# A change to a kernel

A Trainium2 kernel in raw Bass. Each change is traced through the code before it is run; then its result is given, and at the end why.

## The inputs

The reference program's inputs, by name, type and shape:

~~~text
x: float32 [4, 1024, 256]
ctx_1024: float32 [4, 154, 256]
fside_BxSxS2_0: float32 [4, 1024, 154]
L0_attn_cons_vec: float32 [16]
L0_attn_Wq: float32 [256, 256]
L0_attn_bq: float32 [256]
L0_attn_Wk: float32 [256, 256]
L0_attn_bk: float32 [256]
L0_attn_Wv: float32 [256, 256]
L0_attn_bv: float32 [256]
L0_attn_cg_W: float32 [256, 16]
L0_attn_cg_b: float32 [16]
L0_attn_am_W: float32 [16, 16]
L0_attn_am_b: float32 [16]
L0_attn_ca_Win: float32 [256, 768]
L0_attn_ca_bin: float32 [768]
L0_attn_ca_Wout: float32 [256, 256]
L0_attn_ca_bout: float32 [256]
L0_attn_mc_Win: float32 [256, 768]
L0_attn_mc_bin: float32 [768]
L0_attn_mc_Wout: float32 [256, 256]
L0_attn_mc_bout: float32 [256]
L0_attn_Wo: float32 [256, 256]
L0_attn_bo: float32 [256]
L0_xattn_Wq: float32 [256, 256]
L0_xattn_bq: float32 [256]
L0_xattn_Wk: float32 [256, 256]
L0_xattn_bk: float32 [256]
L0_xattn_Wv: float32 [256, 256]
L0_xattn_bv: float32 [256]
L0_xattn_Wo: float32 [256, 256]
L0_xattn_bo: float32 [256]
L0_xattn_distance_scaling: float32 []
L0_ffn_gate_w: float32 [256, 8]
L0_ffn_w_gate: float32 [8, 256, 512]
L0_ffn_w_up: float32 [8, 256, 512]
L0_ffn_w_down: float32 [8, 512, 256]
L0_ffn_ws_gate: float32 [256, 512]
L0_ffn_ws_up: float32 [256, 512]
L0_ffn_ws_down: float32 [512, 256]
~~~

## The kernel

This version passes the check below. Parts that the changes do not touch are left out, as marked.

~~~python
from collections import namedtuple
from contextlib import ExitStack
import concourse.bass as bass
from concourse import mybir
F32 = mybir.dt.float32
FR = mybir.dt.float32r
U32 = mybir.dt.uint32
I32 = mybir.dt.int32
BF = mybir.dt.bfloat16
ALU = mybir.AluOpType
ACT = mybir.ActivationFunctionType
AX = mybir.AxisListType
P = 128
B = 4
S = 1024
H = 256
KH = H // P
TOK = B * S
CH = 512
NT = CH // P
CPB = S // CH
NCH = TOK // CH
# ... lines 23 to 36 left out
NE = 8
# ... lines 38 to 60 left out
def identity_phase(nc, ident):
    with ExitStack() as stack:
        k = Kit(nc, stack, "id")
        ones = k.sem("ones")
# ... lines 65 to 67 left out
        def _(dve):
            dve.memset(ident[:], 1.0).then_inc(ones, 1)
        @block.gpsimd
        def _(pool):
            pool.wait_ge(ones, 1)
# ... lines 73 to 75 left out
def input_projections(nc, A, scr, ident, first, first_in):
    with ExitStack() as stack:
        k = Kit(nc, stack, "in")
        Q0, K0, G0, CQ, CK, V0, CV = (n * H for n in range(7))
        NW = 7 * H
        raw, wa, wb = k.sb("raw", [P, KH, NW]), k.sb("wa", [P, KH, NW], FR), k.sb("wb", [P, KH, NW], FR)
# ... lines 82 to 99 left out
        cg_done, wa_done, w_done, am_done, v_set, cons_set, g_ps, g_done = (
            k.sem(n) for n in ("cg_done", "wa_done", "w_done", "am_done", "v_set", "cons_set", "g_ps", "g_done"))
# ... lines 102 to 124 left out
        def _(sp):
            for src, col in ((A["L0_attn_Wq"], Q0), (A["L0_attn_Wk"], K0), (A["L0_attn_Wv"], V0)):
                sp.dma_start(raw[:, :, col:col + H], src.rearrange("(k p) n -> p k n", p=P)).then_inc(w_in, 16)
            ca = A["L0_attn_ca_Win"].rearrange("(k p) n -> p k n", p=P)
            sp.dma_start(raw[:, :, CQ:CQ + 2 * H], ca[:, :, 0:2 * H]).then_inc(w_in, 16)
            sp.dma_start(raw[:, :, CV:CV + H], ca[:, :, 2 * H:3 * H]).then_inc(w_in, 16)
# ... lines 131 to 166 left out
        def _(pool):
# ... lines 168 to 176 left out
            with pool.Fori(0, B) as b:
                for hf in range(CPB):
                    i = 2 * b + hf
                    for s in range(NS):
                        pool.wait_ge(a_done, NS * i + s + 1)
                        pool.tensor_tensor(ab[:, s % 4, 1], t[:, s % 4], ab[:, s % 4, 0], ALU.subtract).then_inc(b_done, 1)
        @block.tensor
        def _(pe):
# ... lines 185 to 196 left out
            def chunk(i, hf, more):
                pe.wait_ge(xb_done, i + 2)
                la, lb = halves(xa[:, hf]), halves(xb[:, hf])
                for n in range(NB):
# ... lines 201 to 209 left out
                    if kinds[n] == "v":
                        tok = slice((n - NB + NT) * P, (n - NB + NT + 1) * P)
                        mm3(pe, pso[:, n % 2], [x[:, tok] for x in la], [x[:, tok] for x in lb],
                            halves(wa, slice(V0, V0 + 2 * H)), halves(wb, slice(V0, V0 + 2 * H))).then_inc(mm_done, 1)
                    else:
                        w = slice(wcol[n], wcol[n] + P)
                        mm3(pe, pso[:, n % 2], halves(wa, w), halves(wb, w), la, lb).then_inc(mm_done, 1)
            turn(0)
            pe.wait_ge(w_done, 1)
# ... lines 219 to 265 left out
        def _(dve):
# ... lines 267 to 269 left out
            for kh in range(KH):
                dve.tensor_copy(raw[:, kh, G0:G0 + H].rearrange("p (h d) -> p h d", h=NH),
# ... lines 272 to 277 left out
            dve.tensor_copy(wa[:], raw[:]).then_inc(wa_done, 1)
            dve.wait_ge(wa_done, 1)
            dve.tensor_tensor(wb[:], raw[:], wa[:].bitcast(F32), ALU.subtract).then_inc(w_done, 1)
# ... lines 281 to 283 left out
            def take(i, slot):
                dve.wait_ge(xa_done, i + 1)
                dve.tensor_tensor(xb[:, slot], psx[:], xa[:, slot].bitcast(F32), ALU.subtract).then_inc(xb_done, 1)
# ... lines 287 to 324 left out
NTILE = 2 * TOK // SLOTS + NE - 1
# ... lines 326 to 329 left out
BT = 2
SHARED = TOK // (BT * P)
def expert_matrices(A, e):
    if e == NE:
# ... lines 334 to 337 left out
    for dst, name, r, part in ((q, "q", 0, 0), (k, "k", 0, 0), (q, "q", 1, 0), (k, "k", 1, 1)):
# ... lines 339 to 349 left out
def attend_narrow(nc, scr, A, side, first, first_in, pair, pair_in):
    with ExitStack() as stack:
# ... lines 352 to 434 left out
        def _(pool):
# ... lines 436 to 442 left out
            pieces = [(e, m) for e in range(NE + 1) for m in range(3)]
# ... lines 444 to 452 left out
            for n, (e, m) in enumerate(pieces):
# ... lines 454 to 458 left out
                pool.tensor_tensor(pair[:, n % 2, 1], wraw[:, n % 2], pair[:, n % 2, 0].bitcast(F32), ALU.subtract)\
                    .then_inc(lo_done, 1)
                pool.wait_ge(lo_done, n + 1)
                pool.dma_start(scr["ws"][e * P:(e + 1) * P, :, m * PIECE:(m + 1) * PIECE], pair[:, n % 2].bitcast(F32))\
# ... lines 463 to 587 left out
def wide_attentions(nc, A, scr, ident, pair, pair_in, context, context_in):
    with ExitStack() as stack:
# ... lines 590 to 599 left out
        ONES = 32
# ... lines 601 to 613 left out
        ones = k.sb("ones", [P, ONES])
# ... lines 615 to 701 left out
        raw = ab[:].rearrange("p r a n -> p (r a n)")
        def raw_weights(ncols):
            return raw[:, 0:KH * ncols].rearrange("p (k n) -> p k n", k=KH)
# ... lines 705 to 943 left out
        def _(pool):
            def split_weights(done, src, first, kh):
# ... lines 946 to 948 left out
                pool.tensor_tensor(w[:, 1, kh, part], src[:, kh, part], w[:, 0, kh, part].bitcast(F32), ALU.subtract).then_inc(w_lo, 1)
# ... lines 950 to 973 left out
            for x in range(END):
# ... lines 975 to 999 left out
                for kind, what, c, n in at(x - 2):
                    i = number(kind, c)
                    u = buffers(kind, c)
                    if what == "mix":
                        pool.wait_ge(za_done, KH * i + n + 1)
                        pool.tensor_tensor(u.zb[:, n], u.a[:, n], u.za[:, n].bitcast(F32), ALU.subtract).then_inc(zb_done, 1)
# ... lines 1006 to 1009 left out
        def _(pe):
# ... lines 1011 to 1060 left out
            def glue(kind, what, c, n):
# ... lines 1062 to 1067 left out
                if what == "sums":
                    for j in range(HP):
                        pe.wait_ge(sum_done[j], (KC - 1) * (c + 1))
                    for j in range(HP):
                        last = pe.matmul(dst[j * ONES:(j + 1) * ONES], ones[:], sums[:, c % CPB, j], start=True, stop=True)
# ... lines 1073 to 1210 left out
        def _(dve):
# ... lines 1212 to 1231 left out
            def answer(kind, what, c, n):
# ... lines 1233 to 1252 left out
                elif what == "query":
# ... lines 1254 to 1256 left out
                    dve.scalar_tensor_tensor(out=b.ab[:, q % ABR, 1], in0=src, scalar=by, in1=b.ab[:, q % ABR, 0],
                                             op0=ALU.add, op1=ALU.subtract).then_inc(pg_free, 1)
# ... lines 1259 to 1275 left out
                elif what == "turn":
                    dve.wait_ge(xa_done, KH * c + n + 1)
                    xa, xb = turned(c)
                    dve.tensor_tensor(xb[:, n], src, xa[:, n].bitcast(F32), ALU.subtract).then_inc(pg_free, 1)
# ... lines 1280 to 1285 left out
            def reciprocals(i):
# ... lines 1287 to 1293 left out
                dve.tensor_tensor(recip[:, 1], rden[:], recip[:, 0], ALU.subtract).then_inc(recip_lo, 1)
# ... lines 1295 to 1298 left out
            dve.memset(ones[:], 1.0).then_inc(ones_set, 1)
# ... lines 1300 to 1305 left out
            for x in range(END):
# ... lines 1307 to 1316 left out
                for kind, what, c, n in at(x - 2):
                    if what == "wide":
# ... lines 1319 to 1321 left out
                        dve.tensor_tensor(u.cnb[:, n], u.c64[:, n], u.cna[:, n].bitcast(F32), ALU.subtract).then_inc(cnb_done, 1)
# ... lines 1323 to 1331 left out
                if x == NSTEP:
# ... lines 1333 to 1335 left out
                    dve.tensor_tensor(selflo[:, 0:NSELF], flat[:, 0:NSELF], selfhi[:, 0:NSELF], ALU.subtract).then_inc(self_lo, 1)
                if x in prepared:
                    reciprocals(number(*prepared[x]))
def load_context(eng, A, tiles, loaded, n):
    ctx, raw, kbias, vbias, scaling = tiles
    if n == 0:
        eng.dma_start(ctx[:], A["ctx_1024"].rearrange("b (c e) h -> e (b c) h", c=2)).then_inc(loaded[0], 16)
    if n in (1, 2):
        eng.dma_start(raw[:, :, (n - 1) * H:n * H], A["L0_xattn_" + ("Wk", "Wv")[n - 1]].rearrange("(k p) n -> p k n", p=P))\
# ... lines 1345 to 1352 left out
def context_projections(nc, A, scr, ident, dist, distF, distT, tiles, loaded, queries, queries_in, keys, identF):
    with ExitStack() as stack:
# ... lines 1355 to 1357 left out
        ctx, raw, kbias, vbias, scaling = tiles
        ctx_in, w_in, small_in = loaded
        wa, wb = k.sb("wa", [P, KH, 2 * H], FR), k.sb("wb", [P, KH, 2 * H], FR)
# ... lines 1361 to 1367 left out
        names = ("zeroed", "ones_set", "wa_done", "w_done", "s_chain", "ln_done", "scaled", "px_ready", "xa_done",
                 "xb_done", "k_ready", "t_done", "a_done", "b_done", "v_ready", "v_done", "pd_ready", "pd_act", "pd_dve",
                 "stored", "rounded")
        (zeroed, ones_set, wa_done, w_done, s_chain, ln_done, scaled, px_ready, xa_done, xb_done, k_ready, t_done, a_done,
# ... lines 1372 to 1395 left out
        def _(pool):
# ... lines 1397 to 1406 left out
            for s in range(len(k_units)):
                pool.wait_ge(a_done, s + 1)
                pool.tensor_tensor(ab[:, s, 1], t[:, s], ab[:, s, 0], ALU.subtract).then_inc(b_done, 1)
# ... lines 1410 to 1414 left out
        def _(pe):
# ... lines 1416 to 1423 left out
            pe.wait_ge(w_done, 1)
            for n, (j, u) in enumerate(k_units):
# ... lines 1426 to 1428 left out
                mm3(pe, po[:, n % 2, 0:HB * EP].rearrange("p (e n) -> p e n", n=EP), halves(wa, w), halves(wb, w),
                    halves(xa, blocks), halves(xb, blocks)).then_inc(k_ready, 1)
            for n in range(NE_):
# ... lines 1432 to 1436 left out
                mm3(pe, po[0:EP, n % 2, 0:H], halves(xa, n), halves(xb, n), halves(wa, w), halves(wb, w)).then_inc(v_ready, 1)
# ... lines 1438 to 1468 left out
        def _(dve):
            dve.memset(tiny[:], 1e-9).then_inc(s_chain, 1)
            dve.wait_ge(w_in, 32)
            dve.tensor_copy(wa[:], raw[:]).then_inc(wa_done, 1)
            dve.wait_ge(wa_done, 1)
            dve.tensor_tensor(wb[:], raw[:], wa[:].bitcast(F32), ALU.subtract).then_inc(w_done, 1)
            for n, (kh, u) in enumerate(x_units):
                dve.wait_ge(xa_done, n + 1)
                blocks = slice(HB * u, HB * u + HB)
                dve.tensor_tensor(xb[:, kh, blocks, 0:E2], px[:, n % 2, :, 0:E2], xa[:, kh, blocks, 0:E2].bitcast(F32), ALU.subtract)\
# ... lines 1479 to 1506 left out
def attend_cross(nc, scr, ident, distF, distT, queries, queries_in, ks, identF):
    with ExitStack() as stack:
# ... lines 1509 to 1603 left out
        def _(pool):
# ... lines 1605 to 1607 left out
            for b in range(B):
                if b >= 2:
                    pool.wait_ge(biased_ready, NSTEP * NG * (b - 1))
                for e in range(2):
                    pool.tensor_copy(biasa[:, b % 2, e], distT[:, b, e]).then_inc(biasa_done, 1)
                    pool.wait_ge(biasa_done, 2 * b + e + 1)
                    pool.tensor_tensor(biasb[:, b % 2, e], distT[:, b, e], biasa[:, b % 2, e].bitcast(F32), ALU.subtract)\
# ... lines 1615 to 1713 left out
        def _(dve):
# ... lines 1715 to 1731 left out
            def reciprocals(b):
                dve.wait_ge(den_in, 16 * b + 16)
                dve.reciprocal(rden[:], den[:]).then_inc(recip_done, 1)
                dve.wait_ge(recip_done, b + 1)
                if b:
                    dve.wait_ge(recip_out, 32 * b)
                dve.tensor_copy(recip[:, 0].bitcast(FR), rden[:]).then_inc(recip_hi, 1)
                dve.wait_ge(recip_hi, b + 1)
                dve.tensor_tensor(recip[:, 1], rden[:], recip[:, 0], ALU.subtract).then_inc(recip_lo, 1)
            dve.memset(mneg[:], 0.0).then_inc(mneg_set, 1)
            dve.wait_ge(mneg_set, 1)
            for n in range(NM):
                unit(0, n)
            for G in range(NGRP):
                for s in range(NSTEP):
                    qh, e = divmod(s, 2)
                    done = NSTEP * G + s
                    dve.wait_ge(plain_ready, done + 1)
                    if done >= 2:
                        dve.wait_ge(pv_done, done - 1)
                    cols = slice(qh * CH, (qh + 1) * CH)
                    dve.tensor_tensor(probs[:, s % 2, PLAIN], pst[0:EP, PLAIN],
                                      distT[:, G // NG, e, cols].unsqueeze(1).broadcast_to([EP, 2, CH]), ALU.add).then_inc(add_done, 1)
                    if G + 1 < NGRP:
                        for n in range(PER * s, PER * s + PER):
                            unit(G + 1, n)
# ... lines 1758 to 1764 stand in the diff
        k = Kit(nc, stack, "ex")
        TT = TOK // P
        SH2 = SHARED - SH1
        BLOCK = BT * P
        WS = 2 * EW
        NGB = 3
        FIRST = 2 * SH1
        SECOND = FIRST + NTILE
        LAST = NTILE - 1
        ROUNDS = (NTILE - 1) // NX - 1
# ... lines 1775 to 1782 stand in the diff
        wflat = w[:].rearrange("p s a n -> p (s a n)").bitcast(FR)
        gated, hid = k.sb("gated", [P, 2, CH]), k.sb("hid", [P, 2, CH])
        ha, hb = k.sb("ha", [P, 2, CH], FR), k.sb("hb", [P, 2, CH], FR)
        early = k.sb("early", [P, BT * ASIDE, H])
        NST = 4
        PER = 2
        stats, mv = k.sb("stats", [P, NST, BT, 6]), k.sb("mv", [P, NST, BT, 2])
        std, rstd, lean, eps = k.sb("std", [P, NST, BT]), k.sb("rstd", [P, NST, BT]), k.sb("lean", [P, NST, BT]), k.sb("eps", [P, 1])
        other = k.sb("other", [P, TT, 2])
        which, until, rows_of = k.sb("which", [P, NTILE], I32), k.sb("until", [P, NE], I32), k.sb("rows_of", [P, NTILE], U32)
        lt = early[0:NE, ASIDE:ASIDE + 4].rearrange("p (n b) h -> p n (b h)", n=2)
        grid = [P, TT, NE]
        logits = early[:, ASIDE + 4].rearrange("p (t e) -> p t e", e=NE)
        with ExitStack() as passing:
            r = Kit(nc, passing, "ro")
            raw, wa, wb = r.sb("raw", [P, KH, NE]), r.sb("wa", [P, KH, NE], FR), r.sb("wb", [P, KH, NE], FR)
            rank = r.sb("rank", [P, NE])
            MOST = TOK // SLOTS
            step, number, lanes, row, spare = (r.sb("step", [P, MOST]), r.sb("number", [P, NTILE]), r.sb("lanes", [P, P]), r.sb("row", [P, 1]),
                                               r.sb("spare", [P, NTILE + 1]))
            upper, ones = r.sb("upper", [P, P]), r.sb("ones", [P, P])
            upperF, onesF = r.sb("upperF", [P, P], FR), r.sb("onesF", [P, P], FR)
            restart, plain = r.sb("restart", [P, NE, TT]), r.sb("plain", [P, NE])
            with ExitStack() as joining:
                r = Kit(nc, joining, "pc")
                obias = r.sb("obias", [P, H])
# ... lines 1809 to 1817 left out
            place, running, within = (r.sb(n, [P, NE, TT]) for n in ("place", "running", "within"))
            both = r.sb("both", [P, NE, TT], FR)
            steps = r.sb("steps", [P, NE, MOST])
            after = r.sb("after", [P, NTILE, NE])
            blocks, end, shift = r.sb("blocks", [P, NE]), r.sb("end", [P, NE]), r.sb("shift", [P, NE])
# ... lines 1823 to 1845 left out
        py = k.ps("py", [P, BT, CH])
        ring = k.ps("ring", [P, KH, CH])
        psx, psh = ring[:, 0].rearrange("p (k n) -> p k n", k=KH), ring[:, 1].rearrange("p (f n) -> p f n", f=FB)
        pl, pt = ring[0:NE, 0], ring[:, 1, 0:NT * NE].rearrange("p (t e) -> p t e", e=NE)
        counted = psx.rearrange("p k (e t) -> p k e t", e=NE)
        inverse = ring[:, 1, 0:2 * NTILE].rearrange("p (a n) -> p a n", a=2)
        g_in, shared_in, experts_in, w_in, w_ready = k.sem("g_in"), k.sem("shared_in"), k.sem("experts_in"), k.sem("w_in"), k.sem("w_ready")
        wa_done, w_done, rank_set, l_ready, l_done, t_ready, t_done, chain, less_top, exp_done = (k.sem(n) for n in (
            "wa_done", "w_done", "rank_set", "l_ready", "l_done", "t_ready", "t_done", "chain", "less_top", "exp_done"))
        tri_set, tables, plain_set, cast_done, chosen_both, c_ready, shares_done, routed = (k.sem(n) for n in (
            "tri_set", "tables", "plain_set", "cast_done", "chosen_both", "c_ready", "shares_done", "routed"))
# ... lines 1857 to 1865 left out
        y_ready, y_taken, acc_done = k.sem("y_ready"), k.sem("y_taken"), k.sem("acc_done")
# ... lines 1867 to 1871 left out
        recip_done, recip_hi, recip_lo, spread_out, cn_done, cna_done, cnb_done, projected, res_done, nstats_done = (k.sem("n_" + n) for n in (
            "recip_done", "recip_hi", "recip_lo", "spread_out", "cn_done", "cna_done", "cnb_done", "projected", "res_done", "stats_done"))
# ... lines 1874 to 1882 left out
        def unit_of(c):
            return range(c - LEAD, c - LEAD + 1) if LEAD <= c < LEAD + LED else ()
        def joined(c):
            return range(PER * (c - 1), PER * c) if c > 0 else ()
        def group_of(u):
            return range(u - MARK, u - MARK + 1) if MARK <= u < MARK + NGROUP else ()
# ... lines 1889 to 1893 left out
        def _(sp):
            def load(expert, n):
                sp.dma_start(w[:, n], scr["ws"][expert * P:(expert + 1) * P]).then_inc(w_in, 16)
            def load_rows(c):
                heads, tok = chunk(c)
                if c >= 2:
                    sp.wait_ge(cnb_done, KH * (c - 1))
                for n in range(KH):
                    part = slice(heads.start + n * NH // KH, heads.start + (n + 1) * NH // KH)
                    sp.dma_start(c64[:, c % 2, n], craw_v[part, 0:HD, tok]).then_inc(c_in[c % 2], 16)
            def load_residual(c):
                if c >= 3:
                    sp.wait_ge(x_done, NT * (c - 2))
                sp.dma_start(xt[:, c % 3], scr["x1"][c * CH:(c + 1) * CH].rearrange("(t p) h -> p t h", p=P)).then_inc(xt_in[c % 3], 16)
            def load_reciprocals(c):
                heads, tok = chunk(c)
                if c >= 2:
                    sp.wait_ge(spread_out, KH * (c - 1))
                for part in range(2):
                    sp.dma_start(rs[32 * part:32 * part + NH, c % 2].bitcast(F32), scr["rself"][part, heads, tok]).then_inc(rs_in[c % 2], 16)
            last = slice((B - 1) * NH, B * NH)
            load_rows(0)
            sp.wait_ge(rs_zero, 1)
            load_reciprocals(0)
            sp.dma_start(oraw, A["L0_xattn_Wo"].rearrange("(k p) n -> p k n", p=P)).then_inc(o_in, 16)
            sp.dma_start(obias[:], rows(A["L0_xattn_bo"])).then_inc(obias_in, 16)
            load_residual(0)
            load_rows(1)
# ... lines 1922 to 1931 stand in the diff
                    for part in range(2):
                        sp.dma_start(scr["rself"][part, last].rearrange("x (k n) -> x k n", n=P), recip[:, part]).then_inc(recip_out, 16)
                if c + 2 == CPB * (B - 1):
                    sp.wait_ge(recip_out, 32)
                if c + 2 < NCH:
# ... lines 1937 to 1942 stand in the diff
            sp.dma_start(w[:, 1], scr["ws"][0:P]).then_inc(experts_in, 16)
            sp.wait_ge(tagged, 2)
            sp.wait_ge(shares_done, 2)
            sp.dma_start(x_v[0], acc[:]).then_inc(x_out[0], 16)
            sp.wait_ge(relabelled, 2)
            sp.dma_start(x_v[1], acc[:]).then_inc(x_out[1], 16)
            sp.wait_ge(experts_in, 16)
            sp.sem_inc(w_ready, 2)
            sp.wait_ge(routed, 2)
            sp.wait_ge(y_ready, BT * SH1)
            load(1, 0)
            sp.wait_ge(w_in, 16)
            sp.sem_inc(w_ready, 1)
            for e in range(2, NE + 1):
                freed = sp.value_load(until[0:1, e - 2:e - 1], min_val=1, max_val=BT * SH1 + NTILE)
                sp.wait_ge(y_ready, freed)
                load(e, (e + 1) % 2)
                sp.wait_ge(w_in, 16 * e)
                sp.sem_inc(w_ready, 1)
            def fetch(q):
                sp.dma_start(got[:, q % NGB].rearrange("p t c h -> p t (c h)"), y_v[q]).then_inc(got_in[q % NGB], 16)
            sp.wait_ge(all_back, 1)
            for q in range(NGB):
                fetch(q)
            for q in range(NPAIR):
                if q + NGB < NPAIR:
# ... lines 1969 to 1974 left out
        def _(pool):
# ... lines 1976 to 2000 left out
            def lower_rows(c):
                for n in range(KH):
# ... lines 2003 to 2005 left out
                    pool.tensor_tensor(cnb[:, c % 2, n], c64[:, c % 2, n], cna[:, c % 2, n].bitcast(F32), ALU.subtract)\
# ... lines 2007 to 2010 left out
            for e in range(NE):
                pool.memset(rank[:, e:e + 1], float(NE - e)).then_inc(rank_set, 1)
            pool.iota(acc[:, :, H:H + 1].bitcast(I32), [[2, TT], [0, 1]], base=0, channel_multiplier=2 * TT).then_inc(tagged, 1)
            pool.iota(other[:, :, 0:1].bitcast(I32), [[2, TT], [0, 1]], base=1, channel_multiplier=2 * TT).then_inc(tagged, 1)
            pool.memset(ones[:], 1.0).then_inc(tri_set, 1)
            pool.memset(restart[:], 1.0).then_inc(tri_set, 1)
            pool.iota(step[:], [[SLOTS, MOST]], base=0, channel_multiplier=0, allow_small_or_imprecise_dtypes=True)\
                .then_inc(tables, 1)
            pool.iota(number[:], [[1, NTILE]], base=0, channel_multiplier=0, allow_small_or_imprecise_dtypes=True)\
                .then_inc(tables, 1)
            pool.wait_ge(tri_set, 2)
            pool.memset(restart[:, :, 0:1], 0.0).then_inc(tables, 1)
            pool.affine_select(out=upper[:], in_=ones[:], compare_op=ALU.is_gt, fill=0.0, base=0,
                               pattern=[[1, P]], channel_multiplier=-1).then_inc(tables, 1)
            pool.wait_ge(tables, 4)
            pool.memset(step[:, 0:1], -1.0).then_inc(tables, 1)
            pool.iota(lanes[:], [[1, P]], base=0, channel_multiplier=0, allow_small_or_imprecise_dtypes=True).then_inc(tables, 1)
            pool.iota(row[:], [[1, 1]], base=0, channel_multiplier=1, allow_small_or_imprecise_dtypes=True).then_inc(tables, 1)
            pool.iota(spare[:].rearrange("p (n m) -> p n m", m=BLANK), [[0, (NTILE + 1) // BLANK], [P, BLANK]], base=JUNK + 1,
                      channel_multiplier=1, allow_small_or_imprecise_dtypes=True).then_inc(tables, 1)
# ... lines 2031 to 2052 left out
                                        yrow[:, i % 2], None).then_inc(back[i % 2], 16)
                if i:
                    pool.wait_ge(back[(i - 1) % 2], 16 * ((i - 1) // 2 + 1))
                    pool.sem_inc(y_free, 1)
                    if i - 1 + NX < NTILE:
                        fetch(i - 1 + NX)
            pool.wait_ge(back[LAST % 2], 16 * (LAST // 2 + 1))
            pool.sem_inc(all_back, 1)
            for q in range(NPAIR):
                pool.wait_ge(got_in[q % NGB], 16 * (q // NGB + 1))
                pool.tensor_tensor(got[:, q % NGB, :, 0], got[:, q % NGB, :, 0], got[:, q % NGB, :, 1], ALU.add).then_inc(summed, 1)
            for n in range(NX):
                pool.wait_ge(rows_in[n], 16 * len(range(n, NTILE, NX)))
        @block.tensor
        def _(pe):
            def matrix(at, part, first, n, cols):
                return wflat[:, bass.ds(at + part * EW + first + n * cols, cols)]
            def ends(at, part, f):
                lo = at + part * EW + D0 + f * H
                return wflat[:, lo:lo + H]
            def spread(c):
                pe.wait_ge(rs_in[c % 2], 32 * (c // 2 + 1))
                for n in range(KH):
                    if 1 <= c <= 2:
                        pe.wait_ge(cn_done, KH * (c - 1) + n + 1)
                    if c >= 3:
                        pe.wait_ge((l_done, t_done)[n], c - 2)
                    pe.matmul(ring[:, n], sel[:, n], rs[:, c % 2], start=True, stop=True).then_inc(spread_out, 1)
            def project(c):
                pe.wait_ge(cnb_done, KH * c + KH)
                for tt in range(NT):
                    if NT * c + tt >= BT:
                        pe.wait_ge(res_done, NT * c + tt - BT + 1)
                    tok = slice(tt * P, (tt + 1) * P)
                    la, lb = [cna[:, c % 2, x, tok] for x in range(KH)], [cnb[:, c % 2, x, tok] for x in range(KH)]
                    mm3(pe, py[:, tt % BT, H:2 * H], la, lb, [oa[:, n] for n in range(KH)], [ob[:, n] for n in range(KH)])\
                        .then_inc(projected, 1)
            def turn_rows(c):
                pe.wait_ge(x_done, NT * c + NT)
                for n in range(KH):
                    if c + 2 < NCH:
                        pe.wait_ge(cn_done, KH * (c + 2) + n + 1)
                    else:
                        pe.wait_ge((l_done, t_done)[n], c)
                    for tt in range(NT):
                        last = pe.transpose(ring[:, n, tt * P:(tt + 1) * P], acc[:, NT * c + tt, n * P:(n + 1) * P], ident[:])
                    last.then_inc(turned, 1)
            def logit(c):
                if c == 0:
                    pe.wait_ge(w_done, 1)
                pe.wait_ge(xl_done, KH * c + KH)
                tok = slice(c * CH, (c + 1) * CH)
                mm3(pe, pl, halves(wa), halves(wb), halves(xa, tok), halves(xb, tok)).then_inc(l_ready, 1)
            def logit_turn(c):
                pe.wait_ge(l_done, c + 1)
                pe.wait_ge(xl_done, KH * (c + 1))
                if c >= 1:
                    pe.wait_ge(t_done, c)
                for tt in range(NT):
                    last = pe.transpose(pt[:, tt], lt[:, c % 2, tt * P:(tt + 1) * P], ident[0:NE, 0:NE])
                last.then_inc(t_ready, 1)
            def shared_hidden(c, p, u, at):
                tok = bass.ds(c * BLOCK, BLOCK)
                for dst, first_, free, ready in ((pg, G0, gated_done, g_ready), (pu, U0, hid_done, u_ready)):
                    pe.wait_ge(free, u + 1)
                    for f in range(2):
                        lo = at + first_ + (2 * p + f) * P
                        la, lb = ([wflat[:, lo + part * EW + n * D:lo + part * EW + n * D + P] for n in range(KH)] for part in range(2))
                        last = mm3(pe, dst[:, u % 2, f * BLOCK:(f + 1) * BLOCK], la, lb, halves(xa, tok), halves(xb, tok))
                    last.then_inc(ready, 1)
            def shared_down(c, p, u, at):
                if p == 0:
                    pe.wait_ge(acc_done, BT * c + BT)
# ... lines 2126 to 2135 left out
            def count():
                pe.wait_ge(cast_done, 2)
                pe.wait_ge(chosen_both, 1)
                pe.wait_ge(t_done, NCH)
                pe.matmul(counted[:, 0], upperF[:], both[:], start=True, stop=True)
                pe.matmul(counted[:, 1], onesF[:], both[:], start=True, stop=True).then_inc(c_ready, 1)
# ... lines 2142 to 2162 left out
            def expert_of(i):
                return pe.value_load(which[0:1, bass.ds(i, 1)], min_val=0, max_val=NE - 1)
            def hidden(i, par, e, at):
                pe.wait_ge(w_ready, e + 2)
                pe.wait_ge(xb_done, i + 1)
                for dst, first_, free, ready in ((pg, G0, gated_done, g_ready), (pu, U0, hid_done, u_ready)):
                    pe.wait_ge(free, FIRST + i + 1)
                    last = mm3(pe, dst[:, par], [xsa[:, par, n] for n in range(KH)], [xsb[:, par, n] for n in range(KH)],
                               [matrix(at, 0, first_, n, D) for n in range(KH)], [matrix(at, 1, first_, n, D) for n in range(KH)])
                    last.then_inc(ready, 1)
            def down(i, par, at):
                pe.wait_ge(b_done, FIRST + i + 1)
                pe.wait_ge(y_taken, i + 1)
                for f in range(FB):
                    da, db = (matrix(at, part, D0, f, H) for part in range(2))
                    for n, (x, y) in enumerate(((ha, da), (ha, db), (hb, da))):
                        last = pe.matmul(py[:, par, 0:H], x[:, par, f * P:(f + 1) * P], y, start=(f == 0 and n == 0),
                                         stop=(f == FB - 1 and n == 2))
                last.then_inc(y_ready, 1)
            def hidden_unit(u):
                c, p = divmod(u, 2)
                shared_hidden(c, p, u, 0)
            def down_unit(u):
                c, p = divmod(u, 2)
                shared_down(c, p, u, 0)
            pe.wait_ge(sel_done, 2)
# ... lines 2189 to 2210 stand in the diff
                hidden_unit(u)
                down_unit(u - 1)
                for g in group_of(u - 1):
                    invert(g)
            down_unit(FIRST - 1)
            pe.wait_ge(routed, 2)
            turn(0, 0, 0)
            turn(1, 1, 0)
            pe.wait_ge(acc_done, BT * SH1 + BT)
            e = expert_of(0)
            at = offset(e)
            hidden(0, 0, e, at)
            turn(2, 2, 0)
            turn_hidden(0, 0)
            def tiles(base, r, count):
                e = expert_of(base + 1)
                ats = [None, offset(e)]
                for n in range(1, count + 1):
                    hidden(base + n, n % 2, e, ats[1])
                    if n == 1:
                        ats[0] = offset(expert_of(base))
                    if n < count:
                        e = expert_of(base + n + 1)
                        ats.append(offset(e))
                    down(base + n - 1, (n - 1) % 2, ats.pop(0))
                    if not (isinstance(base, int) and base + n + 2 >= NTILE):
# ... lines 2237 to 2242 left out
            pe.wait_ge(w_ready, NE + 2)
            for c in range(SH2):
                u = SECOND + 2 * c
                shared_hidden(SH1 + c, 0, u, WS)
                if c == 0:
                    down(LAST, LAST % 2, at)
                else:
                    shared_down(SH1 + c - 1, 1, u - 1, WS)
                shared_hidden(SH1 + c, 1, u + 1, WS)
                if c == 0:
                    pe.wait_ge(y_taken, NTILE + 2)
                shared_down(SH1 + c, 0, u, WS)
            shared_down(SHARED - 1, 1, SECOND + 2 * SH2 - 1, WS)
        @block.scalar
        def _(act):
            def gate(u, buf):
                act.wait_ge(g_ready, u + 1)
                act.wait_ge(hid_done, u + 1)
                act.activation(gated[:, buf], pg[:, buf], ACT.Silu).then_inc(gated_done, 1)
# ... lines 2262 to 2285 left out
                for n in range(BT):
                    tile_ = acc[:, BT * q + n, 0:H]
                    act.activation(tile_, tile_, ACT.Identity, bias=lean[:, q % NST, n:n + 1], scale=rstd[:, q % NST, n:n + 1])\
                        .then_inc(norm_done, 1)
            act.sem_inc(y_taken, 2)
            act.sem_inc(y_free, 2)
            def copy_logits(c):
                act.wait_ge(l_ready, c + 1)
                if c >= 2:
                    act.wait_ge(t_ready, c - 1)
                act.activation(lt[:, c % 2], pl, ACT.Copy).then_inc(l_done, 1)
            def upper_rows(c):
                for n in range(KH):
                    act.wait_ge(cn_done, KH * c + n + 1)
                    if c >= 2:
                        act.wait_ge(projected, NT * (c - 1))
                    act.activation(cna[:, c % 2, n], c64[:, c % 2, n], ACT.Copy).then_inc(cna_done, 1)
            def normalise_rows(c):
                act.wait_ge(slopes_done, c + 1)
                for tt in range(NT):
                    act.activation(acc[:, NT * c + tt, 0:H], xt[:, c % 3, tt], ACT.Identity, bias=shift_by[:, c % 2, tt:tt + 1],
                                   scale=slope[:, c % 2, tt:tt + 1]).then_inc(x_done, 1)
            def take_rows(c):
                for n in range(KH):
                    act.wait_ge(turned, KH * c + n + 1)
                    act.activation(xa[:, n, c * CH:(c + 1) * CH], ring[:, n], ACT.Copy).then_inc(xu_done, 1)
# ... lines 2312 to 2325 stand in the diff
            act.activation(prob[:], prob[:], ACT.Exp).then_inc(exp_done, 1)
            act.wait_ge(eps_set, 1)
            act.wait_ge(tables, 8)
            for u in range(LED, FIRST):
                gate(u, u % 2)
                for g in group_of(u):
                    name(g)
            take(0, 0)
            take(1, 1)
            gate(FIRST, 0)
            take(2, 0)
            upper_half(0, 0)
            def tiles(base, count):
                for n in range(1, count + 1):
                    gate(FIRST + base + n, n % 2)
                    keep(base + n - 1, (n - 1) % 2, n - 1)
                    if not (isinstance(base, int) and base + n + 2 >= NTILE):
                        take(base + n + 2, n % 2)
                    upper_half(base + n, n % 2)
            with act.Fori(0, ROUNDS) as r:
                tiles(NX * r, NX)
            tiles(NX * ROUNDS, NX)
            for c in range(SH2):
                u = SECOND + 2 * c
                gate(u, u % 2)
                for q in joined(c - 1):
                    deviations(q)
                gate(u + 1, (u + 1) % 2)
# ... lines 2354 to 2364 left out
        def _(dve):
# ... lines 2366 to 2378 left out
            def scores():
                dve.wait_ge(t_done, NCH)
                link(dve.tensor_reduce(top[:], logits, AX.X, ALU.max))
                dve.tensor_tensor(prob[:], logits, over(top), ALU.subtract).then_inc(less_top, 1)
# ... lines 2383 to 2386 left out
            def first_choice():
                dve.wait_ge(rank_set, NE)
# ... lines 2389 to 2400 left out
            def starts():
# ... lines 2402 to 2406 left out
                link(dve.tensor_tensor(steps[:], grown.broadcast_to([P, NE, MOST]), step[:].unsqueeze(1).broadcast_to([P, NE, MOST]),
                                       ALU.is_gt))
                link(dve.tensor_reduce(blocks[:], steps[:], AX.X, ALU.add))
                link(dve.tensor_tensor_scan(end[:], plain[:], blocks[:], 0.0, ALU.mult, ALU.add))
                link(dve.tensor_tensor(shift[:], end[:], blocks[:], ALU.subtract))
                link(dve.tensor_scalar(shift[:], shift[:], float(SLOTS), None, ALU.mult))
            def places():
                link(dve.tensor_tensor(place[:], running[:], within[:], ALU.subtract))
                link(dve.tensor_tensor(place[:], place[:], shift[:].unsqueeze(2).broadcast_to([P, NE, TT]), ALU.add))
# ... lines 2416 to 2425 left out
            def experts_of_tiles():
                link(dve.tensor_tensor(after[:], number[:].unsqueeze(2).broadcast_to([P, NTILE, NE]),
                                       end[:].unsqueeze(1).broadcast_to([P, NTILE, NE]), ALU.is_ge))
                link(dve.tensor_reduce(expert[:], after[:], AX.X, ALU.add))
                dve.tensor_scalar(which[:], expert[:], float(NE - 1), None, ALU.min).then_inc(routed, 1)
                dve.tensor_scalar(until[:], end[:], float(BT * SH1), None, ALU.add).then_inc(routed, 1)
# ... lines 2432 to 2451 left out
            def shared_hidden(u, buf):
                product(u, buf)
                dve.wait_ge(hid_done, u + 3)
                dve.tensor_copy(ha[:, buf], hid[:, buf]).then_inc(a_done, 1)
                dve.wait_ge(a_done, u + 1)
                dve.tensor_tensor(hb[:, buf], hid[:, buf], ha[:, buf].bitcast(F32), ALU.subtract).then_inc(b_done, 1)
            def lower_half(u, par):
                dve.wait_ge(a_done, u + 1)
                dve.tensor_tensor(hb[:, par], ring[:, 1], ha[:, par].bitcast(F32), ALU.subtract)\
                    .then_inc(b_done, 1)
            def take(i, par):
                dve.wait_ge(xa_done, i + 1)
                dve.tensor_tensor(xsb[:, par], psx[:, :, 0:SLOTS], xsa[:, par].bitcast(F32), ALU.subtract).then_inc(xb_done, 1)
            def accumulate(first_, c, into):
                for n in range(BT):
                    dve.wait_ge(y_ready, first_ + n + 1)
                    dve.tensor_tensor(into[:, BT * c + n, 0:H], acc[:, BT * c + n, 0:H], py[:, n, 0:H], ALU.add).then_inc(acc_done, 1)
            def combine(q):
                pair = acc[:, BT * q:BT * q + BT, 0:H]
                dve.wait_ge(acc_done, BT * q + 2 * BT)
# ... lines 2472 to 2490 left out
            dve.sem_inc(acc_done, BT)
            dve.memset(eps[:], EPS).then_inc(eps_set, 1)
            def reciprocals():
# ... lines 2494 to 2498 left out
                dve.tensor_tensor(recip[:, 1], rden, recip[:, 0], ALU.subtract).then_inc(recip_lo, 1)
# ... lines 2500 to 2502 left out
                    dve.wait_ge(spread_out, KH * c + n + 1)
                    dve.tensor_tensor(c64[:, c % 2, n], c64[:, c % 2, n], ring[:, n], ALU.mult).then_inc(cn_done, 1)
            def add(c, tt):
                if tt == 0:
                    dve.wait_ge(biased, c + 1)
                dve.wait_ge(projected, NT * c + tt + 1)
                dve.tensor_tensor(xt[:, c % 3, tt], xt[:, c % 3, tt], py[:, tt % BT, H:2 * H], ALU.add).then_inc(res_done, 1)
                dve.wait_ge(res_done, NT * c + tt + 1)
                if c >= 2:
                    dve.wait_ge(nmv_done, NT * (c - 2) + tt + 1)
                dve.bn_stats(nstats[:, c % 2, tt], xt[:, c % 3, tt]).then_inc(nstats_done, 1)
            def spreads(c):
                dve.wait_ge(nstats_done, NT * c + NT)
                if c >= 2:
                    dve.wait_ge(slopes_done, c - 1)
                for tt in range(NT):
                    dve.bn_aggr(nmv[:, c % 2, tt], nstats[:, c % 2, tt]).then_inc(nmv_done, 1)
            def take_logits(c):
                dve.wait_ge(t_ready, c + 1)
                dve.tensor_copy(logits[:, c * NT:(c + 1) * NT], pt).then_inc(t_done, 1)
            def take_rows(c):
                for n in range(KH):
                    dve.wait_ge(xu_done, KH * c + n + 1)
                    tok = slice(c * CH, (c + 1) * CH)
                    dve.tensor_tensor(xb[:, n, tok], ring[:, n], xa[:, n, tok].bitcast(F32), ALU.subtract).then_inc(xl_done, 1)
            def join_block(c):
# ... lines 2529 to 2534 stand in the diff
            dve.wait_ge(sel_set, 1)
            dve.tensor_copy(sel[0:32], self32[:]).then_inc(sel_done, 1)
            dve.tensor_copy(sel[32:64], self32[:]).then_inc(sel_done, 1)
            multiply(0)
            dve.wait_ge(o_in, 16)
# ... lines 2540 to 2558 stand in the diff
                    multiply(c + 1)
                if c < NCH:
# ... lines 2561 to 2573 stand in the diff
                if u and u % 2 == 0:
                    join_block(u // 2 - 1)
                if u == PICK1:
# ... lines 2577 to 2585 stand in the diff
                if u == SPLIT:
                    tiles_and_lanes()
                for g in group_of(u):
                    mark(g)
                if u == INDEX:
                    index()
                if u == OWNER:
                    experts_of_tiles()
            accumulate(BT * (SH1 - 1), SH1 - 1, acc)
            take(0, 0)
            take(1, 1)
            product(FIRST, 0)
            take(2, 0)
            lower_half(FIRST, 0)
            def tiles(base, count):
                for n in range(1, count + 1):
                    product(FIRST + base + n, n % 2)
                    if not (isinstance(base, int) and base + n + 2 >= NTILE):
                        take(base + n + 2, n % 2)
                    lower_half(FIRST + base + n, n % 2)
            with dve.Fori(0, ROUNDS) as r:
                tiles(NX * r, NX)
            tiles(NX * ROUNDS, NX)
            for c in range(SH2):
                u = SECOND + 2 * c
                shared_hidden(u, u % 2)
                if c:
                    accumulate(BT * SH1 + NTILE + BT * (c - 1), SH1 + c - 1, acc)
                shared_hidden(u + 1, (u + 1) % 2)
# ... lines 2615 to 2618 left out
            accumulate(BT * SH1 + NTILE + BT * (SH2 - 1), SHARED - 1, acc)
# ... lines 2620 to 2628 left out
def decoder_layer(nc, A, out):
    scr = {name: nc.dram_tensor("scr_" + name, shape, F32, kind="Internal").ap() for name, shape in dict(
# ... lines 2631 to 2634 left out
        xm=[CPB, GH * CH], xcraw=[B * NH * AH, S], ws=[(NE + 1) * P, 2, EW], xs=[XROWS, ROW], ys=[JUNK + BLANK * P, H]).items()}
    def named(**names):
        return {key: scr[name] for key, name in names.items()}
    with ExitStack() as stack:
# ... lines 2639 to 2644 left out
        with ExitStack() as inner:
            k = Kit(nc, inner, "context")
            context = (k.sb("rows", [E2, 2 * B, H]), k.sb("raw", [P, KH, 2 * H]), k.sb("kbias", [P, KH]), k.sb("vbias", [P, H]),
# ... lines 2648 to 2661 left out
            with ExitStack() as early:
                dist = Kit(nc, early, "raw").sb("dist", [P, B, S // P, S2])
# ... lines 2664 to 2696 left out
~~~

## The check

Each version is built for the chip and then run in the instruction-level simulator with its race detector on. The run must end, and the outputs must be finite and agree with the reference within bounds. A version can fail by a data race, a semaphore race, a deadlock, NaN or inf, wrong values, a read of memory that it has not written, or a refusal by the build. The simulator fills memory that was never written with NaN and refuses most reads of bytes that still belong to an earlier tile.

## Change 1, to the kernel above

~~~diff
--- before.py
+++ after.py
@@ -1758,7 +1758,7 @@
                 if G >= NG and G % NG == 1:
                     reciprocals(G // NG - 1)
 ASIDE = SHARED // 2
-SH1 = 5 * SHARED // 8
+SH1 = 11 * SHARED // 16
 NX = 10
 def run_experts(nc, A, scr, ident, xa, xb, acc, w, out):
     with ExitStack() as stack:
@@ -1775,8 +1775,8 @@
         NPAIR = TT // BT
         GN = 8
         NGROUP = 2 * TT // GN
-        LEAD, LED = 6, 3
-        PICK1, PICK2, SHARE, START, PLACE, SPLIT, MARK = range(LED, LED + 7)
+        LEAD, LED = 2, 7
+        PICK1, PICK2, START, PLACE, SPLIT, MARK = range(LED, LED + 6)
         INDEX = MARK + NGROUP
         OWNER = INDEX + 1
         MAGIC = 12582912.0
@@ -1922,10 +1922,9 @@
             load_reciprocals(1)
             load_residual(1)
             sp.dma_start(den, craw_v[last, HD].rearrange("x (k n) -> x k n", n=P)).then_inc(den_in, 16)
-            sp.dma_start(raw[:], A["L0_ffn_gate_w"].rearrange("(k p) n -> p k n", p=P)).then_inc(g_in, 16)
             sp.wait_ge(ob_done, 1)
             load_residual(2)
-            sp.dma_start(w[:, 0], scr["ws"][NE * P:(NE + 1) * P]).then_inc(shared_in, 16)
+            sp.dma_start(raw[:], A["L0_ffn_gate_w"].rearrange("(k p) n -> p k n", p=P)).then_inc(g_in, 16)
             for c in range(NCH):
                 if c == 1:
                     sp.wait_ge(recip_lo, 1)
@@ -1937,6 +1936,9 @@
                     load_reciprocals(c + 2)
                 if c + 2 < NCH:
                     load_rows(c + 2)
+                if c == 1:
+                    for part in range(2):
+                        sp.dma_start(w[:, 0, part], scr["ws"][NE * P:(NE + 1) * P, part]).then_inc(shared_in, 16)
                 if c + 3 < NCH:
                     load_residual(c + 3)
             sp.wait_ge(projected, NT * NCH)
@@ -2189,22 +2191,25 @@
             spread(0)
             pe.wait_ge(ob_done, 1)
             for c in range(NCH + 2):
+                if c < NCH:
+                    project(c)
                 if c >= 2:
                     logit(c - 2)
-                if c < NCH:
-                    project(c)
+                for u in unit_of(c):
+                    pe.wait_ge(shared_in, 32)
+                    hidden_unit(u)
                 if c >= 2:
                     logit_turn(c - 2)
                 if c + 1 < NCH:
                     spread(c + 1)
                 for u in unit_of(c):
-                    pe.wait_ge(shared_in, 16)
-                    hidden_unit(u)
+                    if u % 2:
+                        down_unit(u - 1)
                 if 1 <= c <= NCH:
                     turn_rows(c - 1)
                 for u in unit_of(c):
-                    if u:
-                        down_unit(u - 1)
+                    if u % 2:
+                        down_unit(u)
             for u in range(LED, FIRST):
                 if u == START:
                     count()
@@ -2312,14 +2317,14 @@
             act.sem_inc(gated_done, 2)
             upper_rows(0)
             for c in range(NCH + 2):
+                if 1 <= c <= NCH:
+                    normalise_rows(c - 1)
                 if c >= 2:
                     copy_logits(c - 2)
-                if 1 <= c <= NCH:
-                    normalise_rows(c - 1)
+                for u in unit_of(c):
+                    gate(u, u % 2)
                 if c + 1 < NCH:
                     upper_rows(c + 1)
-                for u in unit_of(c):
-                    gate(u, u % 2)
                 if 1 <= c <= NCH:
                     take_rows(c - 1)
             act.wait_ge(less_top, 1)
@@ -2529,6 +2534,16 @@
                 if c == ASIDE:
                     dve.wait_ge(x_out[1], 16)
                 accumulate(BT * c, c, early if c < ASIDE else acc)
+            def tables_of_router():
+                dve.wait_ge(g_in, 16)
+                dve.tensor_copy(wa[:], raw[:]).then_inc(wa_done, 1)
+                dve.memset(plain[:], 1.0).then_inc(plain_set, 1)
+                dve.wait_ge(wa_done, 1)
+                dve.tensor_tensor(wb[:], raw[:], wa[:].bitcast(F32), ALU.subtract).then_inc(w_done, 1)
+                dve.wait_ge(plain_set, 1)
+                dve.wait_ge(tables, 8)
+                dve.tensor_copy(upperF[:], upper[:]).then_inc(cast_done, 1)
+                dve.tensor_copy(onesF[:], ones[:]).then_inc(cast_done, 1)
             dve.memset(rs.bitcast(F32), 0.0).then_inc(rs_zero, 1)
             dve.memset(sel[:].bitcast(F32), 0.0).then_inc(sel_set, 1)
             dve.wait_ge(sel_made, 5)
@@ -2540,19 +2555,12 @@
             dve.tensor_copy(oa, oraw).then_inc(oa_done, 1)
             dve.wait_ge(oa_done, 1)
             dve.tensor_tensor(ob, oraw, oa.bitcast(F32), ALU.subtract).then_inc(ob_done, 1)
-            dve.wait_ge(g_in, 16)
-            dve.tensor_copy(wa[:], raw[:]).then_inc(wa_done, 1)
-            dve.memset(plain[:], 1.0).then_inc(plain_set, 1)
-            dve.wait_ge(wa_done, 1)
-            dve.tensor_tensor(wb[:], raw[:], wa[:].bitcast(F32), ALU.subtract).then_inc(w_done, 1)
-            dve.wait_ge(plain_set, 1)
-            dve.wait_ge(tables, 8)
-            dve.tensor_copy(upperF[:], upper[:]).then_inc(cast_done, 1)
-            dve.tensor_copy(onesF[:], ones[:]).then_inc(cast_done, 1)
             for c in range(NCH + 2):
                 if c < NCH:
                     for tt in range(NT):
                         add(c, tt)
+                for u in unit_of(c):
+                    shared_hidden(u, u % 2)
                 if c >= 2:
                     take_logits(c - 2)
                 if c + 1 < NCH:
@@ -2561,13 +2569,12 @@
                     spreads(c)
                 if c == 0:
                     reciprocals()
-                for u in unit_of(c):
-                    shared_hidden(u, u % 2)
+                    tables_of_router()
                 if 1 <= c <= NCH:
                     take_rows(c - 1)
                 for u in unit_of(c):
-                    if u and u % 2 == 0:
-                        join_block(u // 2 - 1)
+                    if u % 2:
+                        join_block(u // 2)
             scores()
             for u in range(LED, FIRST):
                 shared_hidden(u, u % 2)
@@ -2577,9 +2584,8 @@
                     first_choice()
                 if u == PICK2:
                     second_choice()
-                if u == SHARE:
+                if u == START:
                     shares()
-                if u == START:
                     starts()
                 if u == PLACE:
                     places()
~~~

### Trace

1. Inventory of the diff.
 - `SH1`: 10 to 11 (SHARED = 4096/256 = 16). So SH2 = 5, FIRST = 22, SECOND = 22 + NTILE.
 - `LEAD, LED` = 2, 7; `SHARE` removed; PICK1..MARK = 7..12.
 - SP: the gate load into `raw` (`g_in`) now comes after `ob_done`; the shared weights load as two DMAs at c == 1 (`shared_in` reaches 32).
 - PE: `project` before `logit`; `hidden_unit` before `logit_turn`; two downs per odd unit, on either side of `turn_rows`.
 - ACT: `normalise_rows` first, `gate` before `upper_rows`.
 - DVE: `tables_of_router()` in iteration 0, `shared_hidden` after the adds, `join_block` at odd units, `shares` at START.

2. Constants. NCH = 8, TT = 32, NGROUP = 8. MARK = 12, INDEX = 20, OWNER = 21, below FIRST = 22. FIRST stays even and SECOND moves by 2, so `gate(FIRST, 0)` and every `u % 2` keep their parity. `routed` comes at u = 21, after which PE executes `down_unit(21)` and only then waits for it.

3. Units. `unit_of(c)` gives u = c-2 for c = 2..8, so u = 0..6. Downs in the loop are 0,1 at c = 3; 2,3 at c = 5; 4,5 at c = 7. The later loop starts at u = 7 with `down_unit(6)`. Joins are blocks 0, 1, 2 in the loop, block 3 at u = 8, up to block 9 at u = 20, and block 10 after the loop. None is lost or repeated.

4. Aliases in `early`. `lt` is rows 8..11 and `logits` row 12. Blocks 0..2 write rows 0..5. Block 4 (rows 8, 9) is joined at u = 10, after all `t_done`; block 6 (rows 12, 13) at u = 14, after the choices at 7 and 8 and the shares at 9. The bodies of the choices are left out.

5. SP and weights. Does `hidden_unit(0)` read `w[:, 0]` too early? PE has `pe.wait_ge(shared_in, 32)`, the total of both DMAs, so the full count closes it. SP reaches that load at c = 1 after `recip_lo`, which DVE raises in `reciprocals()` in iteration 0. `raw` comes before `dve.wait_ge(g_in, 16)`, and `logit(0)` still waits for `w_done`. The moved block keeps its waits for `wa_done`, `plain_set` and `tables`.

6. Does iteration 2 cycle? PE: `project(2)`, `logit(0)`, `hidden(0)`. ACT: `normalise_rows(1)`, `copy_logits(0)` after `l_ready`, `gate(0)` after `g_ready`. DVE: add(2), `shared_hidden(0)` after the gate, `take_logits(0)`. PE has issued `logit` and `hidden` before it needs any of their consumers, and `xl_done` for chunk 0 comes from DVE iteration 1. No cycle shows in the printed waits.

7. Banks of `py`. It is [P, 2, 512] fp32, one 2 KiB bank per index. `project` writes `py[:, tt % BT, H:2 * H]`; the shared result is read at `py[:, n, 0:H]`. Both halves lie in the same bank and in the same quadrants. Could a projection's start clear the bits of an open down group? Downs 0 and 1 are issued in one iteration with only `turn_rows` between, and that writes `ring`. No projection falls between the halves, so the sum survives.

8. Who orders the join's read of `py` against the next projection? Before the change, units sat at c = 6..8: block 0 finished at c = 8, after the last projection. Now `down_unit(1)` ends PE iteration 3, and iteration 4 opens with `project(4)`. Its waits:
 - `pe.wait_ge(cnb_done, KH * c + KH)`, value 10;
 - `pe.wait_ge(res_done, NT * c + tt - BT + 1)`, value 15 for tt = 0 and 16 for tt = 1.
 `res_done` reaches 16 at the end of DVE's add(3), at the head of DVE iteration 3. The `cnb_done` chain for chunk 4 begins with `multiply(4)`, also in DVE iteration 3, before the join. ACT's `upper_rows(4)` waits for `projected` 12, finished in PE iteration 2, and Pool's split follows it. None of these values requires `join_block(0)`.

9. DVE ends iteration 3 with `accumulate(0, 0, early)`: wait `y_ready` 1, read `py[:, 0, 0:H]`; wait `y_ready` 2, read `py[:, 1, 0:H]`; each adds to `acc_done`. The first PE wait on that `acc_done` is in `shared_down` for block 1 (value 4), at c = 5, after `project(4)`. Once the second `y_ready` has fired, PE may write bank 0 or bank 1 while DVE reads that bank. The columns differ, but the Trainium skill's PSUM page says a TensorE write and a VectorE read of one bank and quadrant at once collide even at disjoint columns, so protection must be by bank. The same gap occurs with `join_block(1)` and `project(6)`.

10. Is the reverse direction closed, downs against DVE's adds? At c = 3, `down_unit(0)` follows `spread(4)`, whose n = 1 matmul waits for `t_done` 2; DVE raises that after add(3). Closed. c = 5 is closed by `spread(6)` and `t_done` 4. At c = 7, `spread(8)` is not issued. `logit_turn(5)` needs `t_done` 5, from DVE iteration 6; `hidden_unit(5)` needs `hid_done` 6, from an earlier product; down's printed `acc_done` wait is 6, from `join_block(1)`. None follows add(7), which reads `py[:, tt % BT, H:2 * H]`. The old order placed `turn_rows(6)`, with its `t_done` 6 wait, before the down; now `down_unit(4)` precedes it. Lines 2126 to 2135 of `shared_down` are left out and could hold a further wait here, so this second gap is less certain. They likely do not close step 9 either; `project`, printed in full, has no such wait.

11. ACT order. `gate` reads `pg` behind `g_ready` and `hid_done`; `take_rows` stays behind `turned`. Moving `normalise_rows` ahead of `copy_logits` needs `slopes_done` for chunk c-1, whose statistics DVE made in the previous iteration; the code raising `slopes_done` is left out. Nothing printed blocks it.

12. Weighing. Arithmetic, counts and weight loading hold. The fault met first is `project(4)` against `join_block(0)` on the banks of `py`, with no semaphore between; a second one is likely at c = 7. Values would stay right in a run without overlap, since bytes are disjoint, so the expected failure is a report of a PSUM bank race. The doubt left is whether the detector works by bank.

Verdict before the run: it fails with a data race (chance of passing: 17 in 100).

### Result

The version failed with a data race.

~~~text
PsumBankConflict: PSUM bank conflict (core 0): PE WRITE(ex_py) and the earlier DVE READ(ex_py) both use PSUM bank 4, partitions 0-31, and nothing orders them: the earlier instruction is DVE instruction #2436 and engine PE is only synchronized with DVE instructions through #2429.
Prior Instruction I-34747 : DVE TensorTensor wait:S[ex_y_ready]>=1 out=[dt.float32@ex_early_set:[[4096, 128], [1, 256]]] in=[dt.float32@x2_acc_set:[[8256, 128], [1, 256]], dt.float32@ex_py_set:[[1024, 128], [1, 256]]] op=AluOpType.add  update:S[ex_acc_done]++1
Current Instruction I-29048 :  PE Matmult wait:S[ex_n_res_done]>=15 out=[dt.float32@ex_py_set+256:[[1024, 128], [1, 256]]] in=[dt.float32r@ew_w_set+10240:[[12288, 128], [1, 256]], dt.float32r@ew_w_set+6144:[[12288, 128], [1, 128]]] start_tensor_calc=True stop_tensor_calc=False tile_size=(128, 128) tile_position=(0, 0) 
~~~

## Trying a fix

Steps 8 and 9 found this: `project(4)`, here waiting for `ex_n_res_done` 15, meets `join_block(0)`'s read, here after `ex_y_ready` 1, on PSUM bank 4. PE must wait for the join's `acc_done`. Step 10's gap before `down_unit(4)` needs `res_done` 32 from add(7).

~~~diff
--- before.py
+++ after.py
@@ -2193,4 +2193,6 @@
             for c in range(NCH + 2):
                 if c < NCH:
+                    if c > LEAD:
+                        pe.wait_ge(acc_done, BT * ((c - LEAD) // 2) + BT)
                     project(c)
                 if c >= 2:
@@ -2205,4 +2207,5 @@
                 for u in unit_of(c):
                     if u % 2:
+                        pe.wait_ge(res_done, NT * c + NT)
                         down_unit(u - 1)
                 if 1 <= c <= NCH:
~~~

With two initial increments, `acc_done` is 4 after `join_block(0)` and 6 after `join_block(1)`, the values awaited at c = 4 and 6. Both joins need only PE work of earlier iterations. The `res_done` waits, 16, 24 and 32, need only projections already issued, so no cycle appears. What remains is the risk of a fault hidden in the left-out lines, such as the choices, the shares or the bodies that use aliased memory. Chance of passing: 80 in 100.

The patched version passed the check.

The run bears out the cause: with both waits in, no bank conflict is reported (the patched version was not run on a chip). The patch cures the fault and keeps the early units. `project(4)` and `project(6)` give up overlap with the join, tt = 0 included, though bank 0 needs only the join's first add. The `res_done` waits at c = 3 and 5 repeat order that `spread` gives. No version with only the `acc_done` wait was run, so the `res_done` wait is not proven necessary.

## Why change 1 failed

The rule comes from the Trainium skill's PSUM page and the message: protect by bank and quadrant, not by address. In the kernel before the change the units sat at c = 6 to 8, so block 0's second down and its join came after `project(7)`, the last one. On a chip an overlap raises `PSUM_COLLISION` and mostly corrupts the read (not run).

The trace in hindsight. The forecast was right, by the true cause. Steps 8 and 9 decided it, and they hold. The result settles step 12's doubt: the detector works by bank, since the reported columns are disjoint. Step 9's further pair, `project(6)` with `join_block(1)`, was not reported but is closed by the patched version's wait for 6. Step 10's second gap at c = 7 leaned on left-out lines of `shared_down`; no run shows it. The patched version does not have it: `res_done` 32 is awaited before `down_unit(4)`.

To carry over. When work using one half of a PSUM bank is moved in among work using the other half, check both directions for a semaphore that follows the other engine's last access, read or write, counting wait values per trip. Disjoint columns do not protect two engines' accesses to one bank and quadrant.
